# A change to a kernel

A Trainium2 kernel in raw Bass. Each change is traced through the code before it is run; then its result is given, and at the end why.

## The inputs

The reference program's inputs, by name, type and shape:

~~~text
x: float32 [8, 256, 256]
ctx_768: float32 [8, 256, 192]
mask_BxS2_if1: int32 [8, 256]
L0_xattn_Wq: float32 [256, 2048]
L0_xattn_Wk: float32 [192, 2048]
L0_xattn_Wv: float32 [192, 2048]
L0_xattn_Wo: float32 [2048, 256]
L0_xattn_gamma: float32 [256]
L0_xattn_beta: float32 [256]
~~~

## The kernel

This version passes the check below.

~~~python
from contextlib import ExitStack
import numpy as np
import concourse.bass as bass
from concourse import mybir
F32 = mybir.dt.float32
F32R = mybir.dt.float32r
I32 = mybir.dt.int32
ALU = mybir.AluOpType
ACT = mybir.ActivationFunctionType
P = 128
B = 8
S = 256
KV = 256
H = 8
D = 256
DI = 256
DL = 192
EPS = 1e-5
SCALE = 1.0 / D ** 0.5
UP = DL - P
PAIRS = H // 2
STEPS = B * PAIRS
QT = S // P
KT = KV // P
IT = DI // P
DT = D // P
PW = 2 * P + 2 * UP
MASKED = -3.0e38
def attention_kernel(nc, xT, x, ctxT, ctx, mask, wqT, wkT, wvT, wo, gamma, beta, out):
    es = ExitStack()
    with es:
        def sb(name, shape, dt=F32):
            return es.enter_context(nc.sbuf_tensor(name, shape, dt))
        def bank(name, shape):
            return es.enter_context(nc.psum_tensor(name, shape, F32))
        def sem(name):
            return es.enter_context(nc.semaphore(name))
        wq_raw = sb("wq_raw", [P, H * DT, DI])
        wk_raw = sb("wk_raw", [P, H * DT, DL])
        wv_raw = sb("wv_raw", [P, H * DT, DL])
        wo_raw = sb("wo_raw", [P, H * DT, DI])
        A_hi = sb("A_hi", [P, IT, PAIRS * PW], F32R)
        A_lo = sb("A_lo", [P, IT, PAIRS * PW], F32R)
        CL_hi = sb("CL_hi", [P, H, DI], F32R)
        CL_lo = sb("CL_lo", [P, H, DI], F32R)
        CU_hi = sb("CU_hi", [P, PAIRS, DI], F32R)
        CU_lo = sb("CU_lo", [P, PAIRS, DI], F32R)
        gamma_sb = sb("gamma_sb", [P, DI])
        beta_sb = sb("beta_sb", [P, DI])
        ident = sb("ident", [P, P])
        eps_col = sb("eps_col", [P, QT])
        power_col = sb("power_col", [P, QT])
        xT_raw = sb("xT_raw", [P, IT, S])
        xT_hi = sb("xT_hi", [P, IT, S], F32R)
        xT_lo = sb("xT_lo", [P, IT, S], F32R)
        ctxT_raw = sb("ctxT_raw", [P, 2, KV])
        ctxT_hi = sb("ctxT_hi", [P, 2, KV], F32R)
        ctxT_lo = sb("ctxT_lo", [P, 2, KV], F32R)
        ctx_raw = sb("ctx_raw", [P, KT, DL])
        ctxL_hi = sb("ctxL_hi", [P, KT, P], F32R)
        ctxL_lo = sb("ctxL_lo", [P, KT, P], F32R)
        ctxU = sb("ctxU", [P, KT, 3 * UP], F32R)
        mask_raw = sb("mask_raw", [P, KV], I32)
        mask_low = sb("mask_low", [P, KV])
        mask_bias = sb("mask_bias", [P, KV])
        x_res = sb("x_res", [P, QT, DI])
        gL_hi = sb("gL_hi", [P, 2, S], F32R)
        gL_lo = sb("gL_lo", [P, 2, S], F32R)
        gU = sb("gU", [P, 2, S], F32R)
        neg_scores = sb("neg_scores", [P, 2 * QT, KV])
        neg_max = sb("neg_max", [P, 2 * QT])
        probs = sb("probs", [P, 2 * QT, KV])
        row_sum = sb("row_sum", [P, 2 * QT])
        inv_sum = sb("inv_sum", [P, 2 * QT])
        pT_hi = sb("pT_hi", [P, KT, 2, S], F32R)
        pT_lo = sb("pT_lo", [P, KT, 2, S], F32R)
        tL_hi = sb("tL_hi", [P, 2, S], F32R)
        tL_lo = sb("tL_lo", [P, 2, S], F32R)
        tU_small = sb("tU_small", [P, S])
        tU = sb("tU", [P, S])
        tU_hi = sb("tU_hi", [P, S], F32R)
        tU_lo = sb("tU_lo", [P, S], F32R)
        y = sb("y", [P, QT, DI])
        y_scaled = sb("y_scaled", [P, QT, DI])
        y_out = sb("y_out", [P, QT, DI])
        stats = sb("stats", [P, QT, 6])
        mean_var = sb("mean_var", [P, QT, 2])
        var_eps = sb("var_eps", [P, QT])
        rstd = sb("rstd", [P, QT])
        score_bank = [bank("score_bank0", [P, QT, KV]), bank("score_bank1", [P, QT, KV])]
        pT_bank = [bank("pT_bank0", [P, KT, S]), bank("pT_bank1", [P, KT, S])]
        tL_bank = bank("tL_bank", [P, 2, S])
        tU_bank = bank("tU_bank", [P, 2, S])
        gL_bank = bank("gL_bank", [P, 2, S])
        out_bank = bank("out_bank", [P, QT, DI])
        gU_bank = score_bank[1]
        fold_banks = [pT_bank[0], pT_bank[1], tL_bank, tU_bank]
        q_weights_in = [sem(f"q_weights_in{j}") for j in range(PAIRS)]
        o_weights_in = [sem(f"o_weights_in{j}") for j in range(PAIRS)]
        affine_in = sem("affine_in")
        xT_in = sem("xT_in")
        ctxT_in = sem("ctxT_in")
        ctx_in = sem("ctx_in")
        mask_in = sem("mask_in")
        x_res_in = sem("x_res_in")
        out_stored = sem("out_stored")
        constants = sem("constants")
        A_product = sem("A_product")
        A_hi_done = sem("A_hi_done")
        A_split = sem("A_split")
        C_product = sem("C_product")
        C_hi_done = sem("C_hi_done")
        C_split = sem("C_split")
        xT_hi_done = sem("xT_hi_done")
        xT_split = sem("xT_split")
        ctxT_hi_done = sem("ctxT_hi_done")
        ctxT_split = sem("ctxT_split")
        ctx_hi_done = sem("ctx_hi_done")
        ctx_split = sem("ctx_split")
        mask_lowered = sem("mask_lowered")
        mask_ready = sem("mask_ready")
        g_product = sem("g_product")
        g_hi_done = sem("g_hi_done")
        g_split = sem("g_split")
        scores_done = sem("scores_done")
        max_done = sem("max_done")
        exp_done = sem("exp_done")
        inv_done = sem("inv_done")
        probs_done = sem("probs_done")
        pT_done = sem("pT_done")
        pT_hi_done = sem("pT_hi_done")
        pT_split = sem("pT_split")
        t_product = sem("t_product")
        t_hi_done = sem("t_hi_done")
        tU_small_done = sem("tU_small_done")
        tU_summed = sem("tU_summed")
        t_split = sem("t_split")
        out_product = sem("out_product")
        out_bank_read = sem("out_bank_read")
        stats_done = sem("stats_done")
        mean_done = sem("mean_done")
        var_eps_done = sem("var_eps_done")
        rstd_done = sem("rstd_done")
        y_scaled_done = sem("y_scaled_done")
        y_out_done = sem("y_out_done")
        waits_passed = sem("waits_passed")
        block = es.enter_context(nc.Block())
        def batch_of(src, b):
            if isinstance(b, int):
                return src[b]
            return src[bass.ds(b, 1)].rearrange("o p a c -> p (o a) c")
        @block.sync
        def _(sp):
            def load_xT(b):
                sp.dma_start(xT_raw[:], batch_of(xT, b)).then_inc(xT_in, 16)
            def load_ctxT(b):
                sp.dma_start(ctxT_raw[:], batch_of(ctxT, b)).then_inc(ctxT_in, 16)
            def load_ctx(b):
                sp.dma_start(ctx_raw[:], batch_of(ctx, b)).then_inc(ctx_in, 16)
            def load_x_res(b):
                sp.dma_start(x_res[:], batch_of(x, b)).then_inc(x_res_in, 16)
            def load_mask(b):
                src = mask[b:b + 1] if isinstance(b, int) else mask[bass.ds(b, 1)]
                sp.dma_start(mask_raw[:], src.broadcast_to((P, KV))).then_inc(mask_in, 16)
            def store_out(b):
                sp.wait_ge(y_out_done, QT * b + QT)
                sp.dma_start(batch_of(out, b), y_out[:]).then_inc(out_stored, 16)
            sp.sem_inc(out_stored, 16)
            per = 2 * DT
            for j in range(PAIRS):
                tiles = slice(j * per, (j + 1) * per)
                sp.dma_start(wk_raw[:, tiles], wkT[:, tiles]).then_inc(q_weights_in[j], 16)
                sp.dma_start(wq_raw[:, tiles], wqT[:, tiles]).then_inc(q_weights_in[j], 16)
                if j == 0:
                    load_xT(0)
            load_ctxT(0)
            load_mask(0)
            load_ctx(0)
            for j in range(PAIRS):
                tiles = slice(j * per, (j + 1) * per)
                sp.dma_start(wv_raw[:, tiles], wvT[:, tiles]).then_inc(o_weights_in[j], 16)
                sp.dma_start(wo_raw[:, tiles], wo[:, tiles]).then_inc(o_weights_in[j], 16)
            load_x_res(0)
            sp.dma_start(gamma_sb[:], gamma.broadcast_to((P, DI))).then_inc(affine_in, 16)
            sp.dma_start(beta_sb[:], beta.broadcast_to((P, DI))).then_inc(affine_in, 16)
            with sp.Fori(0, B - 1) as b:
                sp.wait_ge(xT_split, b + 1)
                load_xT(b + 1)
                sp.wait_ge(ctxT_split, b + 1)
                load_ctxT(b + 1)
                sp.wait_ge(mask_lowered, b + 1)
                load_mask(b + 1)
                sp.wait_ge(ctx_split, 2 * b + 2)
                load_ctx(b + 1)
                sp.wait_ge(out_bank_read, b + 2)
                load_x_res(b + 1)
                store_out(b)
            store_out(B - 1)
            sp.wait_ge(out_stored, 16 * B + 16)
        @block.tensor
        def _(pe):
            def split_products(into, pairs, first=True, last=True, shared=False):
                for n, (stationary, moving) in enumerate(pairs):
                    ins = nc.tensor.matmul(into, stationary, moving, start=first and n == 0,
                                           stop=last and n == len(pairs) - 1, skip_group_check=shared)
                return ins
            def fold_A(h):
                if h % 2 == 0:
                    pe.wait_ge(q_weights_in[h // 2], 32)
                if h >= len(fold_banks):
                    pe.wait_ge(A_split, 2 * (h - len(fold_banks)) + 2)
                dst = fold_banks[h % len(fold_banks)][:].rearrange("p a c -> p (a c)")
                for i in range(IT):
                    for d in range(DT):
                        ins = nc.tensor.matmul(dst[:, i * DL:(i + 1) * DL],
                                               wq_raw[:, h * DT + d, i * P:(i + 1) * P],
                                               wk_raw[:, h * DT + d, :], start=d == 0, stop=d == DT - 1)
                ins.then_inc(A_product, 1)
            def fold_C(j):
                pe.wait_ge(o_weights_in[j], 32)
                if j == 0:
                    pe.wait_ge(A_split, 2 * H)
                if j >= 2:
                    pe.wait_ge(C_split, 2 * (j - 2) + 2)
                lower, upper = fold_banks[2 * (j % 2)], fold_banks[2 * (j % 2) + 1]
                for hh in range(2):
                    h = 2 * j + hh
                    for d in range(DT):
                        ins = nc.tensor.matmul(lower[:, hh, :], wv_raw[:, h * DT + d, 0:P],
                                               wo_raw[:, h * DT + d, :], start=d == 0, stop=d == DT - 1)
                ins.then_inc(C_product, 1)
                for hh in range(2):
                    h = 2 * j + hh
                    for d in range(DT):
                        ins = nc.tensor.matmul(upper[hh * UP:(hh + 1) * UP, 0, :],
                                               wv_raw[:, h * DT + d, P:DL],
                                               wo_raw[:, h * DT + d, :], start=d == 0, stop=d == DT - 1)
                ins.then_inc(C_product, 1)
            def query_products(t, j, b):
                if j == 0:
                    pe.wait_ge(xT_split, b + 1)
                col = j * PW
                def tile(into, at):
                    pairs = []
                    for i in range(IT):
                        hi, lo = A_hi[:, i, at:at + P], A_lo[:, i, at:at + P]
                        pairs += [(hi, xT_hi[:, i, :]), (hi, xT_lo[:, i, :]), (lo, xT_hi[:, i, :])]
                    return split_products(into, pairs)
                tile(gL_bank[:, 0, :], col)
                tile(gL_bank[:, 1, :], col + P).then_inc(g_product, 1)
                if not (isinstance(t, int) and t == 0):
                    pe.wait_ge(max_done, 4 * t)
                tile(gU_bank[:, 0, :], col + 2 * P).then_inc(g_product, 1)
            def scores(t, j, b):
                if j == 0:
                    pe.wait_ge(ctxT_split, b + 1)
                for hh in range(2):
                    pe.wait_ge(g_split, 3 * t + 2 + hh)
                    for q in range(QT):
                        rows = slice(q * P, (q + 1) * P)
                        hi, lo, up = gL_hi[:, hh, rows], gL_lo[:, hh, rows], gU[:, hh, rows]
                        ins = split_products(score_bank[hh][:, q, :],
                                             [(hi, ctxT_hi[:, 0, :]), (hi, ctxT_lo[:, 0, :]), (lo, ctxT_hi[:, 0, :]),
                                              (up, ctxT_hi[:, 1, :]), (up, ctxT_lo[:, 1, :])])
                    ins.then_inc(scores_done, 1)
            def transposes(t):
                for hh in range(2):
                    pe.wait_ge(probs_done, 2 * t + 1 + hh)
                    for k in range(KT):
                        for q in range(QT):
                            ins = nc.tensor.transpose(pT_bank[hh][:, k, q * P:(q + 1) * P],
                                                      probs[:, hh * QT + q, k * P:(k + 1) * P], ident[:])
                    ins.then_inc(pT_done, 1)
            def context_products(t, j, b):
                if j == 0:
                    pe.wait_ge(C_split, 2 * PAIRS)
                    pe.wait_ge(ctx_split, 2 * b + 2)
                pe.wait_ge(pT_split, 2 * t + 2)
                pairs = []
                for k in range(KT):
                    hi, lo = ctxL_hi[:, k, :], ctxL_lo[:, k, :]
                    pairs += [(hi, pT_hi[:, k]), (hi, pT_lo[:, k]), (lo, pT_hi[:, k])]
                split_products(tL_bank[:], pairs).then_inc(t_product, 1)
                for hh in range(2):
                    cols = slice(0, 2 * UP) if hh == 0 else slice(UP, 3 * UP)
                    pairs = []
                    for k in range(KT):
                        hi_lo = ctxU[:, k, cols]
                        pairs += [(hi_lo, pT_hi[:, k, hh]), (hi_lo, pT_lo[:, k, hh])]
                    ins = split_products(tU_bank[:, hh, :], pairs)
                ins.then_inc(t_product, 1)
            def output_products(t, j, b):
                if j == 0:
                    pe.wait_ge(out_bank_read, b + 1)
                pe.wait_ge(t_split, 2 * t + 1)
                for q in range(QT):
                    rows = slice(q * P, (q + 1) * P)
                    pairs = []
                    for hh in range(2):
                        hi, lo, h = tL_hi[:, hh, rows], tL_lo[:, hh, rows], 2 * j + hh
                        pairs += [(hi, CL_hi[:, h]), (hi, CL_lo[:, h]), (lo, CL_hi[:, h])]
                    split_products(out_bank[:, q, :], pairs, first=j == 0 and q == 0, last=False, shared=True)
                pe.wait_ge(t_split, 2 * t + 2)
                for q in range(QT):
                    rows = slice(q * P, (q + 1) * P)
                    hi, lo = tU_hi[:, rows], tU_lo[:, rows]
                    pairs = [(hi, CU_hi[:, j]), (hi, CU_lo[:, j]), (lo, CU_hi[:, j])]
                    ins = split_products(out_bank[:, q, :], pairs, first=False, last=j == PAIRS - 1, shared=True)
                ins.then_inc(out_product, 1)
            def step(t, j, b, before=True, after=True):
                jb, bb = (j - 1) % PAIRS, b - 1 if j == 0 else b
                ja, ba = (j + 1) % PAIRS, b + 1 if j == PAIRS - 1 else b
                if before:
                    transposes(t - 1)
                scores(t, j, b)
                if before:
                    context_products(t - 1, jb, bb)
                if after:
                    query_products(t + 1, ja, ba)
                if before:
                    output_products(t - 1, jb, bb)
            for h in range(H - 2):
                fold_A(h)
            pe.wait_ge(A_split, 4)
            query_products(0, 0, 0)
            for h in range(H - 2, H):
                fold_A(h)
            scores(0, 0, 0)
            fold_C(0)
            query_products(1, 1, 0)
            for j in range(1, PAIRS):
                fold_C(j)
            pe.wait_ge(constants, 3)
            pe.wait_ge(C_split, 2 * (PAIRS - 1))
            with pe.Fori(0, B - 1) as b:
                for j in range(1, PAIRS):
                    step(PAIRS * b + j, j, b)
                step(PAIRS * b + PAIRS, 0, b + 1)
            for j in range(1, PAIRS):
                step(STEPS - PAIRS + j, j, B - 1, after=j < PAIRS - 1)
            transposes(STEPS - 1)
            context_products(STEPS - 1, PAIRS - 1, B - 1)
            output_products(STEPS - 1, PAIRS - 1, B - 1)
        @block.scalar
        def _(act):
            def hi_part(dst, src):
                return nc.scalar.activation(dst, src, ACT.Copy)
            def A_hi_part(h):
                act.wait_ge(A_product, h + 1)
                src = fold_banks[h % len(fold_banks)][:].rearrange("p a c -> p (a c)")[:, 0:IT * DL] \
                    .rearrange("p (i f) -> p i f", i=IT)
                low = (h // 2) * PW + (h % 2) * P
                up = (h // 2) * PW + 2 * P + (h % 2) * UP
                hi_part(A_hi[:, :, low:low + P], src[:, :, 0:P]).then_inc(A_hi_done, 1)
                hi_part(A_hi[:, :, up:up + UP], src[:, :, P:DL]).then_inc(A_hi_done, 1)
            def C_hi_part(j):
                lower, upper = fold_banks[2 * (j % 2)], fold_banks[2 * (j % 2) + 1]
                act.wait_ge(C_product, 2 * j + 1)
                hi_part(CL_hi[:, 2 * j:2 * j + 2, :], lower[:]).then_inc(C_hi_done, 1)
                act.wait_ge(C_product, 2 * j + 2)
                hi_part(CU_hi[:, j, :], upper[:, 0, :]).then_inc(C_hi_done, 1)
            def xT_hi_part(b):
                act.wait_ge(xT_in, 16 * b + 16)
                hi_part(xT_hi[:], xT_raw[:]).then_inc(xT_hi_done, 1)
            def ctxT_hi_part(b):
                act.wait_ge(ctxT_in, 16 * b + 16)
                hi_part(ctxT_hi[:], ctxT_raw[:]).then_inc(ctxT_hi_done, 1)
            def ctx_hi_part(b):
                act.wait_ge(ctx_in, 16 * b + 16)
                hi_part(ctxL_hi[:], ctx_raw[:, :, 0:P]).then_inc(ctx_hi_done, 1)
                hi_part(ctxU[:, :, 0:UP], ctx_raw[:, :, P:DL]).then_inc(ctx_hi_done, 1)
                hi_part(ctxU[:, :, 2 * UP:3 * UP], ctx_raw[:, :, P:DL]).then_inc(ctx_hi_done, 1)
            def g_hi_part(t):
                act.wait_ge(g_product, 2 * t + 1)
                hi_part(gL_hi[:], gL_bank[:]).then_inc(g_hi_done, 1)
                act.wait_ge(g_product, 2 * t + 2)
                hi_part(gU[0:UP, 0, :], gU_bank[0:UP, 0, :]).then_inc(g_hi_done, 1)
                hi_part(gU[UP:P, 1, :], gU_bank[UP:P, 0, :]).then_inc(g_hi_done, 1)
            def exponentials(t):
                for n in range(2 * QT):
                    act.wait_ge(max_done, 4 * t + 1 + n)
                    nc.scalar.activation(probs[:, n, :], neg_scores[:, n, :], ACT.Exp,
                                         bias=neg_max[:, n:n + 1], scale=-1.0,
                                         accum_out=row_sum[:, n:n + 1]).then_inc(exp_done, 1)
            def pT_hi_part(t):
                for hh in range(2):
                    act.wait_ge(pT_done, 2 * t + 1 + hh)
                    hi_part(pT_hi[:, :, hh, :], pT_bank[hh][:]).then_inc(pT_hi_done, 1)
            def t_hi_part(t):
                act.wait_ge(t_product, 2 * t + 1)
                hi_part(tL_hi[:], tL_bank[:]).then_inc(t_hi_done, 1)
                act.wait_ge(t_product, 2 * t + 2)
                nc.scalar.activation(tU_small[0:UP, :], tU_bank[UP:P, 0, :], ACT.Copy).then_inc(tU_small_done, 1)
                nc.scalar.activation(tU_small[UP:P, :], tU_bank[0:UP, 1, :], ACT.Copy).then_inc(tU_small_done, 1)
            def tU_hi_part(t):
                act.wait_ge(tU_summed, 2 * t + 2)
                hi_part(tU_hi[:], tU[:]).then_inc(t_hi_done, 1)
            def step(t, j, b, before=True, after=True):
                if before:
                    pT_hi_part(t - 1)
                if j == PAIRS - 1 and after:
                    xT_hi_part(b + 1)
                exponentials(t)
                if before:
                    t_hi_part(t - 1)
                    tU_hi_part(t - 1)
                if j == PAIRS - 1 and after:
                    ctxT_hi_part(b + 1)
                if j == 0 and before:
                    ctx_hi_part(b)
                if after:
                    g_hi_part(t + 1)
            A_hi_part(0)
            A_hi_part(1)
            xT_hi_part(0)
            for h in range(2, H - 2):
                A_hi_part(h)
            g_hi_part(0)
            ctxT_hi_part(0)
            for h in range(H - 2, H):
                A_hi_part(h)
            exponentials(0)
            C_hi_part(0)
            g_hi_part(1)
            ctx_hi_part(0)
            for j in range(1, PAIRS):
                C_hi_part(j)
            with act.Fori(0, B - 1) as b:
                for j in range(1, PAIRS):
                    step(PAIRS * b + j, j, b)
                step(PAIRS * b + PAIRS, 0, b + 1)
            for j in range(1, PAIRS):
                step(STEPS - PAIRS + j, j, B - 1, after=j < PAIRS - 1)
            pT_hi_part(STEPS - 1)
            t_hi_part(STEPS - 1)
            tU_hi_part(STEPS - 1)
        @block.vector
        def _(dve):
            def waited():
                dve.sem_inc(waits_passed, 1)
            def lo_part(dst, whole, hi):
                return nc.vector.tensor_tensor(dst, whole, hi.bitcast(F32), ALU.subtract)
            def A_lo_part(h):
                src = fold_banks[h % len(fold_banks)][:].rearrange("p a c -> p (a c)")[:, 0:IT * DL] \
                    .rearrange("p (i f) -> p i f", i=IT)
                low = (h // 2) * PW + (h % 2) * P
                up = (h // 2) * PW + 2 * P + (h % 2) * UP
                dve.wait_ge(A_hi_done, 2 * h + 2)
                lo_part(A_lo[:, :, low:low + P], src[:, :, 0:P], A_hi[:, :, low:low + P]).then_inc(A_split, 1)
                lo_part(A_lo[:, :, up:up + UP], src[:, :, P:DL], A_hi[:, :, up:up + UP]).then_inc(A_split, 1)
            def C_lo_part(j):
                lower, upper = fold_banks[2 * (j % 2)], fold_banks[2 * (j % 2) + 1]
                dve.wait_ge(C_hi_done, 2 * j + 1)
                lo_part(CL_lo[:, 2 * j:2 * j + 2, :], lower[:], CL_hi[:, 2 * j:2 * j + 2, :]).then_inc(C_split, 1)
                dve.wait_ge(C_hi_done, 2 * j + 2)
                lo_part(CU_lo[:, j, :], upper[:, 0, :], CU_hi[:, j, :]).then_inc(C_split, 1)
            def xT_lo_part(b):
                dve.wait_ge(xT_hi_done, b + 1)
                lo_part(xT_lo[:], xT_raw[:], xT_hi[:]).then_inc(xT_split, 1)
            def ctxT_lo_part(b):
                dve.wait_ge(ctxT_hi_done, b + 1)
                lo_part(ctxT_lo[:], ctxT_raw[:], ctxT_hi[:]).then_inc(ctxT_split, 1)
            def ctx_lo_part(b):
                dve.wait_ge(ctx_hi_done, 3 * b + 3)
                lo_part(ctxL_lo[:], ctx_raw[:, :, 0:P], ctxL_hi[:]).then_inc(ctx_split, 1)
                lo_part(ctxU[:, :, UP:2 * UP], ctx_raw[:, :, P:DL], ctxU[:, :, 0:UP]).then_inc(ctx_split, 1)
            def mask_part(b):
                dve.wait_ge(mask_in, 16 * b + 16)
                nc.vector.tensor_scalar(mask_low[:], mask_raw[:], 0, MASKED, ALU.is_equal,
                                        ALU.mult).then_inc(mask_lowered, 1)
                dve.wait_ge(mask_lowered, b + 1)
                nc.vector.tensor_scalar(mask_bias[:], mask_low[:], 4.0, None, ALU.mult).then_inc(mask_ready, 1)
            def g_lo_part(t):
                dve.wait_ge(g_hi_done, 3 * t + 1)
                lo_part(gL_lo[:], gL_bank[:], gL_hi[:]).then_inc(g_split, 1)
                dve.wait_ge(g_hi_done, 3 * t + 3)
                lo_part(gU[UP:P, 0, :], gU_bank[0:UP, 0, :], gU[0:UP, 0, :]).then_inc(g_split, 1)
                lo_part(gU[0:UP, 1, :], gU_bank[UP:P, 0, :], gU[UP:P, 1, :]).then_inc(g_split, 1)
            def maxima(t, b):
                for hh in range(2):
                    dve.wait_ge(mask_ready, b + 1)
                    dve.wait_ge(scores_done, 2 * t + 1 + hh)
                    waited()
                    for q in range(QT):
                        n = hh * QT + q
                        nc.vector.tensor_tensor_reduce(
                            out=neg_scores[:, n, :], in0=score_bank[hh][:, q, :], in1=mask_bias[:],
                            scale=-SCALE, scalar=3.0e38, op0=ALU.add, op1=ALU.min,
                            accum_out=neg_max[:, n:n + 1]).then_inc(max_done, 1)
            def inverse_sum(t, hh):
                dve.wait_ge(exp_done, 4 * t + QT * (hh + 1))
                nc.vector.reciprocal(inv_sum[:, QT * hh:QT * hh + QT],
                                     row_sum[:, QT * hh:QT * hh + QT]).then_inc(inv_done, 1)
            def pT_lo_part(t):
                for hh in range(2):
                    dve.wait_ge(pT_hi_done, 2 * t + 1 + hh)
                    lo_part(pT_lo[:, :, hh, :], pT_bank[hh][:], pT_hi[:, :, hh, :]).then_inc(pT_split, 1)
            def t_lo_part_lower(t):
                dve.wait_ge(t_hi_done, 2 * t + 1)
                lo_part(tL_lo[:], tL_bank[:], tL_hi[:]).then_inc(t_split, 1)
            def t_lo_part_upper(t):
                dve.wait_ge(tU_small_done, 2 * t + 2)
                for hh, part in enumerate((slice(0, UP), slice(UP, P))):
                    nc.vector.tensor_tensor(tU[part, :], tU_bank[part, hh, :], tU_small[part, :],
                                            ALU.add).then_inc(tU_summed, 1)
                dve.wait_ge(t_hi_done, 2 * t + 2)
                lo_part(tU_lo[:], tU[:], tU_hi[:]).then_inc(t_split, 1)
            def residual_and_statistics(b):
                dve.wait_ge(x_res_in, 16 * b + 16)
                dve.wait_ge(out_product, PAIRS * b + PAIRS)
                nc.vector.tensor_tensor(y[:], out_bank[:], x_res[:], ALU.add).then_inc(out_bank_read, 1)
                dve.wait_ge(out_bank_read, b + 2)
                for q in range(QT):
                    nc.vector.bn_stats(stats[:, q, :], y[:, q, :]).then_inc(stats_done, 1)
                for q in range(QT):
                    dve.wait_ge(stats_done, QT * b + q + 1)
                    waited()
                    nc.vector.bn_aggr(mean_var[:, q, :], stats[:, q, :]).then_inc(mean_done, 1)
            def normalise(b):
                for q in range(QT):
                    if q == 0:
                        dve.wait_ge(mean_done, QT * b + QT)
                        dve.wait_ge(rstd_done, b + 1)
                    nc.vector.scalar_tensor_tensor(
                        y_scaled[:, q, :], y[:, q, :], mean_var[:, q, 0:1], gamma_sb[:],
                        ALU.subtract, ALU.mult).then_inc(y_scaled_done, 1)
                dve.wait_ge(out_stored, 16 * b + 16)
                for q in range(QT):
                    dve.wait_ge(y_scaled_done, QT * b + q + 1)
                    nc.vector.scalar_tensor_tensor(
                        y_out[:, q, :], y_scaled[:, q, :], rstd[:, q:q + 1], beta_sb[:],
                        ALU.mult, ALU.add).then_inc(y_out_done, 1)
            def step(t, j, b, before=True, after=True, ends=None):
                if before:
                    pT_lo_part(t - 1)
                if j == PAIRS - 1 and after:
                    xT_lo_part(b + 1)
                maxima(t, b)
                inverse_sum(t, 0)
                if before:
                    t_lo_part_lower(t - 1)
                inverse_sum(t, 1)
                if before:
                    t_lo_part_upper(t - 1)
                if j == PAIRS - 1 and after:
                    ctxT_lo_part(b + 1)
                    mask_part(b + 1)
                if j == 0 and before:
                    ctx_lo_part(b)
                if after:
                    g_lo_part(t + 1)
                if ends is not None:
                    normalise(ends)
                if j == 0 and before:
                    residual_and_statistics(b - 1)
            dve.sem_inc(out_bank_read, 1)
            A_lo_part(0)
            A_lo_part(1)
            xT_lo_part(0)
            for h in range(2, H - 2):
                A_lo_part(h)
            g_lo_part(0)
            ctxT_lo_part(0)
            for h in range(H - 2, H):
                A_lo_part(h)
            mask_part(0)
            maxima(0, 0)
            inverse_sum(0, 0)
            inverse_sum(0, 1)
            C_lo_part(0)
            g_lo_part(1)
            ctx_lo_part(0)
            for j in range(1, PAIRS):
                C_lo_part(j)
            dve.wait_ge(affine_in, 32)
            step(1, 1, 0)
            with dve.Fori(0, B - 1) as b:
                step(PAIRS * b + 2, 2, b)
                step(PAIRS * b + 3, 3, b)
                step(PAIRS * b + 4, 0, b + 1)
                step(PAIRS * b + 5, 1, b + 1, ends=b)
            step(STEPS - 2, 2, B - 1)
            step(STEPS - 1, 3, B - 1, after=False)
            pT_lo_part(STEPS - 1)
            t_lo_part_lower(STEPS - 1)
            t_lo_part_upper(STEPS - 1)
            residual_and_statistics(B - 1)
            normalise(B - 1)
        @block.gpsimd
        def _(pool):
            nc.gpsimd.memset(ident[:], 0.0).then_inc(constants, 1)
            nc.gpsimd.memset(eps_col[:], EPS)
            nc.gpsimd.memset(power_col[:], -0.5).then_inc(constants, 1)
            pool.wait_ge(constants, 2)
            nc.gpsimd.affine_select(out=ident[:], in_=ident[:], compare_op=ALU.not_equal, fill=1.0, base=0,
                                    pattern=[[-1, P]], channel_multiplier=1).then_inc(constants, 1)
            def normalise_probs(t):
                for hh in range(2):
                    rows = slice(QT * hh, QT * hh + QT)
                    inv = inv_sum[:, rows].rearrange("p (n o) -> p n o", o=1).broadcast_to((P, QT, KV))
                    pool.wait_ge(inv_done, 2 * t + 1 + hh)
                    nc.gpsimd.tensor_tensor(probs[:, rows, :], probs[:, rows, :], inv, ALU.mult) \
                        .then_inc(probs_done, 1)
            def deviation(b):
                pool.wait_ge(mean_done, QT * b + QT)
                nc.gpsimd.tensor_tensor(var_eps[:], mean_var[:, :, 1], eps_col[:], ALU.add).then_inc(var_eps_done, 1)
                pool.wait_ge(var_eps_done, b + 1)
                nc.gpsimd.tensor_tensor(rstd[:], var_eps[:], power_col[:], ALU.pow).then_inc(rstd_done, 1)
            for j in range(PAIRS + 1):
                normalise_probs(j)
            with pool.Fori(1, B - 1) as b:
                deviation(b - 1)
                for j in range(1, PAIRS + 1):
                    normalise_probs(PAIRS * b + j)
            deviation(B - 2)
            for j in range(1, PAIRS):
                normalise_probs(STEPS - PAIRS + j)
            deviation(B - 1)
def kernel(x, ctx_768, mask_BxS2_if1, L0_xattn_Wq, L0_xattn_Wk, L0_xattn_Wv, L0_xattn_Wo, L0_xattn_gamma,
           L0_xattn_beta):
    import concourse.bacc as bacc
    from concourse.bass_utils import run_bass_kernel_spmd
    def tiles(a):
        *lead, rows, cols = a.shape
        return np.ascontiguousarray(np.moveaxis(a.reshape(*lead, rows // P, P, cols), -3, -2))
    x, ctx, mask = np.asarray(x), np.asarray(ctx_768), np.asarray(mask_BxS2_if1)
    wq, wk, wv, wo = (np.asarray(w) for w in (L0_xattn_Wq, L0_xattn_Wk, L0_xattn_Wv, L0_xattn_Wo))
    ctxT = ctx.transpose(0, 2, 1)
    arrays = {
        "xT": tiles(x.transpose(0, 2, 1)),
        "x": tiles(x),
        "ctxT": tiles(np.concatenate([ctxT, ctxT[:, P:]], axis=1)),
        "ctx": tiles(ctx),
        "mask": np.ascontiguousarray(mask),
        "wqT": tiles(wq.T),
        "wkT": tiles(wk.T),
        "wvT": tiles(wv.T),
        "wo": tiles(wo),
        "gamma": np.asarray(L0_xattn_gamma).reshape(1, DI),
        "beta": np.asarray(L0_xattn_beta).reshape(1, DI),
    }
    nc = bacc.Bacc("TRN2", target_bir_lowering=False, num_devices=1)
    inputs = {f"in_{name}": a for name, a in arrays.items()}
    args = [nc.dram_tensor(name, a.shape, mybir.dt.from_np(a.dtype), kind="ExternalInput").ap()
            for name, a in inputs.items()]
    out = nc.dram_tensor("out", (B, P, QT, DI), F32, kind="ExternalOutput").ap()
    attention_kernel(nc, *args, out)
    result = run_bass_kernel_spmd(nc, [inputs], core_ids=[0])
    rows = result.results[0]["out"]
    return np.ascontiguousarray(rows.transpose(0, 2, 1, 3)).reshape(B, S, DI)
~~~

## The check

Each version is built for the chip and then run in the instruction-level simulator with its race detector on. The run must end, and the outputs must be finite and agree with the reference within bounds. A version can fail by a data race, a semaphore race, a deadlock, NaN or inf, wrong values, a read of memory that it has not written, or a refusal by the build. The simulator fills memory that was never written with NaN and refuses most reads of bytes that still belong to an earlier tile.

## Change 1, to the kernel above

~~~diff
--- before.py
+++ after.py
@@ -144,6 +144,7 @@
         y_scaled_done = sem("y_scaled_done")
         y_out_done = sem("y_out_done")
         waits_passed = sem("waits_passed")
+        pool_waits_passed = sem("pool_waits_passed")
         block = es.enter_context(nc.Block())
         def batch_of(src, b):
             if isinstance(b, int):
@@ -359,17 +360,9 @@
                 hi_part(CL_hi[:, 2 * j:2 * j + 2, :], lower[:]).then_inc(C_hi_done, 1)
                 act.wait_ge(C_product, 2 * j + 2)
                 hi_part(CU_hi[:, j, :], upper[:, 0, :]).then_inc(C_hi_done, 1)
-            def xT_hi_part(b):
-                act.wait_ge(xT_in, 16 * b + 16)
-                hi_part(xT_hi[:], xT_raw[:]).then_inc(xT_hi_done, 1)
             def ctxT_hi_part(b):
                 act.wait_ge(ctxT_in, 16 * b + 16)
                 hi_part(ctxT_hi[:], ctxT_raw[:]).then_inc(ctxT_hi_done, 1)
-            def ctx_hi_part(b):
-                act.wait_ge(ctx_in, 16 * b + 16)
-                hi_part(ctxL_hi[:], ctx_raw[:, :, 0:P]).then_inc(ctx_hi_done, 1)
-                hi_part(ctxU[:, :, 0:UP], ctx_raw[:, :, P:DL]).then_inc(ctx_hi_done, 1)
-                hi_part(ctxU[:, :, 2 * UP:3 * UP], ctx_raw[:, :, P:DL]).then_inc(ctx_hi_done, 1)
             def g_hi_part(t):
                 act.wait_ge(g_product, 2 * t + 1)
                 hi_part(gL_hi[:], gL_bank[:]).then_inc(g_hi_done, 1)
@@ -398,22 +391,15 @@
             def step(t, j, b, before=True, after=True):
                 if before:
                     pT_hi_part(t - 1)
-                if j == PAIRS - 1 and after:
-                    xT_hi_part(b + 1)
                 exponentials(t)
                 if before:
                     t_hi_part(t - 1)
                     tU_hi_part(t - 1)
                 if j == PAIRS - 1 and after:
                     ctxT_hi_part(b + 1)
-                if j == 0 and before:
-                    ctx_hi_part(b)
                 if after:
                     g_hi_part(t + 1)
-            A_hi_part(0)
-            A_hi_part(1)
-            xT_hi_part(0)
-            for h in range(2, H - 2):
+            for h in range(H - 2):
                 A_hi_part(h)
             g_hi_part(0)
             ctxT_hi_part(0)
@@ -422,7 +408,6 @@
             exponentials(0)
             C_hi_part(0)
             g_hi_part(1)
-            ctx_hi_part(0)
             for j in range(1, PAIRS):
                 C_hi_part(j)
             with act.Fori(0, B - 1) as b:
@@ -454,16 +439,6 @@
                 lo_part(CL_lo[:, 2 * j:2 * j + 2, :], lower[:], CL_hi[:, 2 * j:2 * j + 2, :]).then_inc(C_split, 1)
                 dve.wait_ge(C_hi_done, 2 * j + 2)
                 lo_part(CU_lo[:, j, :], upper[:, 0, :], CU_hi[:, j, :]).then_inc(C_split, 1)
-            def xT_lo_part(b):
-                dve.wait_ge(xT_hi_done, b + 1)
-                lo_part(xT_lo[:], xT_raw[:], xT_hi[:]).then_inc(xT_split, 1)
-            def ctxT_lo_part(b):
-                dve.wait_ge(ctxT_hi_done, b + 1)
-                lo_part(ctxT_lo[:], ctxT_raw[:], ctxT_hi[:]).then_inc(ctxT_split, 1)
-            def ctx_lo_part(b):
-                dve.wait_ge(ctx_hi_done, 3 * b + 3)
-                lo_part(ctxL_lo[:], ctx_raw[:, :, 0:P], ctxL_hi[:]).then_inc(ctx_split, 1)
-                lo_part(ctxU[:, :, UP:2 * UP], ctx_raw[:, :, P:DL], ctxU[:, :, 0:UP]).then_inc(ctx_split, 1)
             def mask_part(b):
                 dve.wait_ge(mask_in, 16 * b + 16)
                 nc.vector.tensor_scalar(mask_low[:], mask_raw[:], 0, MASKED, ALU.is_equal,
@@ -505,10 +480,11 @@
                                             ALU.add).then_inc(tU_summed, 1)
                 dve.wait_ge(t_hi_done, 2 * t + 2)
                 lo_part(tU_lo[:], tU[:], tU_hi[:]).then_inc(t_split, 1)
-            def residual_and_statistics(b):
+            def add_residual(b):
                 dve.wait_ge(x_res_in, 16 * b + 16)
                 dve.wait_ge(out_product, PAIRS * b + PAIRS)
                 nc.vector.tensor_tensor(y[:], out_bank[:], x_res[:], ALU.add).then_inc(out_bank_read, 1)
+            def statistics(b):
                 dve.wait_ge(out_bank_read, b + 2)
                 for q in range(QT):
                     nc.vector.bn_stats(stats[:, q, :], y[:, q, :]).then_inc(stats_done, 1)
@@ -530,11 +506,11 @@
                     nc.vector.scalar_tensor_tensor(
                         y_out[:, q, :], y_scaled[:, q, :], rstd[:, q:q + 1], beta_sb[:],
                         ALU.mult, ALU.add).then_inc(y_out_done, 1)
-            def step(t, j, b, before=True, after=True, ends=None):
+            def step(t, j, b, before=True, after=True, adds=None, ends=None):
+                if adds is not None:
+                    add_residual(adds)
                 if before:
                     pT_lo_part(t - 1)
-                if j == PAIRS - 1 and after:
-                    xT_lo_part(b + 1)
                 maxima(t, b)
                 inverse_sum(t, 0)
                 if before:
@@ -542,25 +518,17 @@
                 inverse_sum(t, 1)
                 if before:
                     t_lo_part_upper(t - 1)
-                if j == PAIRS - 1 and after:
-                    ctxT_lo_part(b + 1)
-                    mask_part(b + 1)
-                if j == 0 and before:
-                    ctx_lo_part(b)
                 if after:
                     g_lo_part(t + 1)
+                if j == PAIRS - 1 and after:
+                    mask_part(b + 1)
+                if adds is not None:
+                    statistics(adds)
                 if ends is not None:
                     normalise(ends)
-                if j == 0 and before:
-                    residual_and_statistics(b - 1)
-            dve.sem_inc(out_bank_read, 1)
-            A_lo_part(0)
-            A_lo_part(1)
-            xT_lo_part(0)
-            for h in range(2, H - 2):
+            for h in range(H - 2):
                 A_lo_part(h)
             g_lo_part(0)
-            ctxT_lo_part(0)
             for h in range(H - 2, H):
                 A_lo_part(h)
             mask_part(0)
@@ -569,22 +537,22 @@
             inverse_sum(0, 1)
             C_lo_part(0)
             g_lo_part(1)
-            ctx_lo_part(0)
             for j in range(1, PAIRS):
                 C_lo_part(j)
             dve.wait_ge(affine_in, 32)
             step(1, 1, 0)
+            step(2, 2, 0)
             with dve.Fori(0, B - 1) as b:
-                step(PAIRS * b + 2, 2, b)
                 step(PAIRS * b + 3, 3, b)
                 step(PAIRS * b + 4, 0, b + 1)
-                step(PAIRS * b + 5, 1, b + 1, ends=b)
-            step(STEPS - 2, 2, B - 1)
+                step(PAIRS * b + 5, 1, b + 1, adds=b)
+                step(PAIRS * b + 6, 2, b + 1, ends=b)
             step(STEPS - 1, 3, B - 1, after=False)
             pT_lo_part(STEPS - 1)
             t_lo_part_lower(STEPS - 1)
             t_lo_part_upper(STEPS - 1)
-            residual_and_statistics(B - 1)
+            add_residual(B - 1)
+            statistics(B - 1)
             normalise(B - 1)
         @block.gpsimd
         def _(pool):
@@ -606,15 +574,49 @@
                 nc.gpsimd.tensor_tensor(var_eps[:], mean_var[:, :, 1], eps_col[:], ALU.add).then_inc(var_eps_done, 1)
                 pool.wait_ge(var_eps_done, b + 1)
                 nc.gpsimd.tensor_tensor(rstd[:], var_eps[:], power_col[:], ALU.pow).then_inc(rstd_done, 1)
-            for j in range(PAIRS + 1):
-                normalise_probs(j)
-            with pool.Fori(1, B - 1) as b:
-                deviation(b - 1)
-                for j in range(1, PAIRS + 1):
-                    normalise_probs(PAIRS * b + j)
-            deviation(B - 2)
-            for j in range(1, PAIRS):
-                normalise_probs(STEPS - PAIRS + j)
+            def waited():
+                pool.sem_inc(pool_waits_passed, 1)
+            def lo_part(dst, whole, hi):
+                return nc.gpsimd.tensor_tensor(dst, whole, hi.bitcast(F32), ALU.subtract)
+            def split_xT(b, last=None):
+                pool.wait_ge(xT_in, 16 * b + 16)
+                if last is not None:
+                    pool.wait_ge(g_product, 2 * last + 2)
+                waited()
+                nc.gpsimd.tensor_copy(xT_hi[:], xT_raw[:]).then_inc(xT_hi_done, 1)
+                pool.wait_ge(xT_hi_done, b + 1)
+                lo_part(xT_lo[:], xT_raw[:], xT_hi[:]).then_inc(xT_split, 1)
+            def ctxT_lo_part(b):
+                pool.wait_ge(ctxT_hi_done, b + 1)
+                lo_part(ctxT_lo[:], ctxT_raw[:], ctxT_hi[:]).then_inc(ctxT_split, 1)
+            def split_ctx(b, last=None):
+                pool.wait_ge(ctx_in, 16 * b + 16)
+                if last is not None:
+                    pool.wait_ge(t_product, 2 * last + 2)
+                waited()
+                lower, upper = ctx_raw[:, :, 0:P], ctx_raw[:, :, P:DL]
+                nc.gpsimd.tensor_copy(ctxL_hi[:], lower).then_inc(ctx_hi_done, 1)
+                nc.gpsimd.tensor_copy(ctxU[:, :, 0:UP], upper).then_inc(ctx_hi_done, 1)
+                nc.gpsimd.tensor_copy(ctxU[:, :, 2 * UP:3 * UP], upper).then_inc(ctx_hi_done, 1)
+                pool.wait_ge(ctx_hi_done, 3 * b + 3)
+                lo_part(ctxL_lo[:], lower, ctxL_hi[:]).then_inc(ctx_split, 1)
+                lo_part(ctxU[:, :, UP:2 * UP], upper, ctxU[:, :, 0:UP]).then_inc(ctx_split, 1)
+            split_xT(0)
+            ctxT_lo_part(0)
+            split_ctx(0)
+            normalise_probs(0)
+            normalise_probs(1)
+            with pool.Fori(0, B - 1) as b:
+                normalise_probs(PAIRS * b + 2)
+                split_xT(b + 1, PAIRS * b + PAIRS - 1)
+                normalise_probs(PAIRS * b + 3)
+                ctxT_lo_part(b + 1)
+                normalise_probs(PAIRS * b + 4)
+                split_ctx(b + 1, PAIRS * b + PAIRS - 1)
+                normalise_probs(PAIRS * b + 5)
+                deviation(b)
+            normalise_probs(STEPS - 2)
+            normalise_probs(STEPS - 1)
             deviation(B - 1)
 def kernel(x, ctx_768, mask_BxS2_if1, L0_xattn_Wq, L0_xattn_Wk, L0_xattn_Wv, L0_xattn_Wo, L0_xattn_gamma,
            L0_xattn_beta):
~~~

### Trace

1. The diff in order.
- Semaphores: `pool_waits_passed` is added.
- Scalar block: `xT_hi_part` and `ctx_hi_part` go, with their calls in `step` and the prologue. `ctxT_hi_part` stays.
- Vector block, helpers: `xT_lo_part`, `ctxT_lo_part` and `ctx_lo_part` go. `residual_and_statistics` splits into `add_residual` and `statistics`.
- Vector `step`: gains `adds`, and `mask_part` moves after `g_lo_part`.
- Vector prologue: the lines `dve.sem_inc(out_bank_read, 1)`, `xT_lo_part(0)`, `ctxT_lo_part(0)` and `ctx_lo_part(0)` are removed.
- Vector loop: rotated by one step, to t = 4b+3 through 4b+6.
- Pool block: gains `split_xT`, `ctxT_lo_part` and `split_ctx`, which write `xT_hi/lo`, `ctxT_lo`, `ctxL_hi/lo` and `ctxU`. Its loop is rewritten.

2. Operand legality on the pool engine. `xT_raw`, `xT_hi`, `ctx_raw`, `ctxU` and the others are all `sb(...)`, hence SBUF. The Trainium skill's GPSIMD page bars that engine from PSUM; no PSUM operand appears in the new code. `tensor_copy` and `tensor_tensor` are both listed or described there. The float32r outputs are typed exactly as the scalar engine's were, and the subtract reads its second operand through `hi.bitcast(F32)`. The skill does not say whether a float32r output is refused on this engine, so a small build risk stays.

3. First trip of the pool's splits. `split_xT(0)` waits `xT_in >= 16`, copies, waits `xT_hi_done >= 1`, subtracts, and `xT_split` becomes 1. The tensor engine's `query_products(0, 0, 0)` waits `xT_split >= 1`: met. The scalar engine then gets `g_product`, runs `g_hi_part(0)` and `ctxT_hi_part(0)`, and `ctxT_hi_done` becomes 1, which the pool's `ctxT_lo_part(0)` waits for. No cycle there, since the pool's first item needs only a DMA. `split_ctx(0)` needs `ctx_in >= 16` and its own three copies; `ctx_split` becomes 2.

4. Do reloads race with the pool's reads? `sp` waits `xT_split >= b + 1` before `load_xT(b + 1)`; that increment hangs on the subtract, issued after the wait on the copy, so both reads of `xT_raw` are complete. For ctx, `ctx_split >= 2` follows both subtracts, and the three copies completed before them through `ctx_hi_done >= 3`. For ctxT, the pool waited for `ctxT_hi_done`, so the scalar read is done as well.

5. Do later splits overwrite live operands? The old order came through the scalar engine's position; the new order is explicit. For b = 0, `split_xT(1, 3)` waits `g_product >= 8`: `query_products(3)` supplies increments 7 and 8, and it is the last reader of batch 0. `split_ctx(1, 3)` waits `t_product >= 8`, which is `context_products(3)`, the last reader of the old ctx. On the last trip, b = 6, the arguments are 27 and the thresholds 56. These are the right last readers.

6. Do the rewritten loops cover every step? Vector: 1 and 2 straight, then 3..6 for b = 0, up to 27..30 for b = 6, then 31. Pool: 0 and 1, then 2..5 up to 26..29, then 30 and 31. Both cover 0..31 with step 0 in the vector prologue. `adds=b` comes at t = 4b+5 and `normalise(b)` at 4b+6, with `deviation(b)` after `normalise_probs(4b+5)`; the pool needs nothing beyond the vector's step 4b+5 for it.

7. The removed increment. Does anything else take `out_bank_read` from 0 to 1? The lines that raise it: formerly `dve.sem_inc(out_bank_read, 1)`, now gone, and `.then_inc(out_bank_read, 1)` in `add_residual`. The `sp.sem_inc(out_stored, 16)` is another semaphore, and the pool's `sem_inc` touches `pool_waits_passed`. So only `add_residual` remains.
The waiters still carry the old offset: `pe.wait_ge(out_bank_read, b + 1)` when j == 0, `sp.wait_ge(out_bank_read, b + 2)`, and `dve.wait_ge(out_bank_read, b + 2)` in `statistics`.

8. Running it with numbers. The tensor engine's loop at b = 0, j = 1 calls `step(1, 1, 0)`: `transposes(0)`, `scores(1)`, `context_products(0)`, `query_products(2)` and `output_products(0, 0, 0)`. The last waits `out_bank_read >= 1`; the value is 0. The first `add_residual` call is at t = 5 with `adds=0`, and waits `out_product >= 4`. `out_product` is raised only at the end of `output_products`, the very call that is blocked, so it is 0. The tensor engine waits on the vector engine, which can never reach its increment.

9. The others at that point. The vector engine finishes `step(1, 1, 0)`, `g_lo_part(2)` included, since `query_products(2)` precedes the block, and stops in `maxima(2, 0)` on `scores_done >= 5`; only 4 have come. The scalar engine stops in step 2 on `pT_done >= 3`, which `transposes(1)` would raise. The pool stops on `inv_done >= 5`. `sp` stops on `out_bank_read >= 2`. All five queues are held, with no timing involved.

10. Could another fault come before the block? Up to there the tensor engine's reads are of batch 0 only. `load_xT(1)`, `load_ctxT(1)`, `load_mask(1)` and `load_ctx(1)` write raw buffers whose readers have completed: step 4 covers three, and `mask_lowered >= 1` covers `mask_raw`. `probs` is scaled after `inv_done`, as before. PSUM sharing of `score_bank[1]` with `gU_bank` keeps `max_done >= 4 * t` unchanged. Nothing unordered turns up before the stall.

11. Forecast weighing. The stall in `output_products(0, 0, 0)` holds on every schedule, since a waited count of 1 has a producer that needs four completions of the waiter. A refusal over float32r on the pool engine is the only earlier candidate, and no line supports it. The expected end is a deadlock.

Verdict before the run: it deadlocks (chance of passing: 2 in 100).

### Result

The version deadlocked.

~~~text
DeadlockException: Deadlock detected!
simulate(): machine quiescent with 9 timeline(s) still parked — deadlock:
  Core 0: DVE waits for ACT, ACT waits for PE, PE waits for DVE.
  The program has branches, so an instruction said to be still to come may never run.
  Core 0: DVE is stuck at I-1427 (TensorTensor, kernel.py:427): pT_hi_done (Sem139) is 2 and must be >= 3. ACT I-1060 (Activation, kernel.py:348) adds 1 on each pass of its loop, and ACT is stuck in that loop at I-1110; 15 more instructions would add to it.
  Core 0: ACT is stuck at I-1110 (Activation, kernel.py:348): pT_done (Sem138) is 2 and must be >= 3. PE I-282 (Matmult, kernel.py:272) adds 1 on each pass of its loop, and PE is stuck in that loop at I-367; 15 more instructions would add to it.
  Core 0: PE is stuck at I-367 (EventSemaphore, just before kernel.py:205): out_bank_read (Sem147) is 0 and must be >= 1. DVE I-1591 (TensorTensor, kernel.py:486) would add 1, but comes 86 instructions after I-1427, where DVE is stuck; 1 more instruction would add to it.
  Core 0: PL is stuck at I-1821 (TensorTensor, kernel.py:570): inv_done (Sem136) is 4 and must be >= 5. DVE I-1441 (Reciprocal, kernel.py:467) would add 1, but comes 12 instructions after I-1427, where DVE is stuck; 11 more instructions would add to it.
  Co
~~~

## Trying a fix

Steps 7 and 8 found this: PE's line shows `out_bank_read` at 0 with 1 required in `output_products`, while DVE's increment sits in `add_residual`. The removal of `dve.sem_inc(out_bank_read, 1)` set it off. Restoring it supplies the initial credit and keeps all three waiters' offsets right.

~~~diff
--- before.py
+++ after.py
@@ -527,4 +527,5 @@
                 if ends is not None:
                     normalise(ends)
+            dve.sem_inc(out_bank_read, 1)
             for h in range(H - 2):
                 A_lo_part(h)
~~~

With the credit, the tensor engine passes batch 0, and `add_residual(b)` raises the count to b + 2 at step 4b+5, before `output_products` of step 4b+4 needs it. The pool's splits wait for the last readers and lie before their own consumers, so no further cycle appears. The remaining risk is numerical: whether the pool's `tensor_copy` rounds to float32r as the scalar engine did. A pass is likely. Chance of passing: 88 in 100.

The patched version passed the check.

The run confirms that the missing credit was the whole fault: with it back, every wait is met and the outputs agree. It was not run on a chip. The patch cures the fault and gives up no overlap; of change 1 it takes back only the deletion of that line. Lowering all three waits on `out_bank_read` by one would be another mend by the code (not run). The pass also answers the forecast's rounding doubt, within the check's bounds.

## Why change 1 failed

A wait needs an increment that is not downstream of itself. The rule comes from the code, and the message confirms it. Before the change, `dve.sem_inc(out_bank_read, 1)` stood first in the vector prologue with no wait in front of it, so the first use of `out_bank` had its credit. A chip would hang too (not run), as the hang page of the Trainium skill names an unsatisfiable set of semaphore waits as a cause.

The trace in hindsight. The forecast was right, by the real cause, which steps 7 and 8 hold. Step 9 is false where it says the vector engine "stops in `maxima(2, 0)` on `scores_done >= 5`". `step(2, 2, 0)` begins with `pT_lo_part(1)`, whose wait is `pT_hi_done >= 3`, and the message shows 2 there. Its stops for the scalar engine and the pool agree with the printed message; the `sp` line is cut off. The float32r doubt of step 2 is settled for the build: the version ran to the stall, and the patched version, with the same pool code, passed. That pass also supports steps 3 to 6 in the simulator.

To carry over. When a change rewrites an engine's prologue, check for every deleted `sem_inc` whether the waits on that semaphore still carry its offset, and then ask whether the next increment depends on the waiter.
